# A change to a kernel

A Trainium2 kernel in raw Bass. Each change is traced through the code before it is run; then its result is given, and at the end why.

## The inputs

The reference program's inputs, by name, type and shape:

~~~text
x: float32 [50000, 128]
src: int32 [25000]
dst: int32 [25000]
edge_attr_128: float32 [25000, 128]
L0_gnn_u: float32 [64, 128]
L0_gnn_W0: float32 [128, 384]
L0_gnn_b0: float32 [128]
L0_gnn_W1: float32 [128, 128]
L0_gnn_b1: float32 [128]
L0_gnn_W2: float32 [128, 128]
L0_gnn_b2: float32 [128]
L0_gnn_g0: float32 [128]
L0_gnn_bt0: float32 [128]
L0_gnn_g1: float32 [128]
L0_gnn_bt1: float32 [128]
L0_gnn_g2: float32 [128]
L0_gnn_bt2: float32 [128]
~~~

## The kernel

This version passes the check below. Parts that the changes do not touch are left out, as marked.

~~~python
import math
import concourse.bass as bass
from concourse import mybir
from contextlib import ExitStack
def gnn_resnorm_kernel(nc, x, src, edge_attr, u, W0, b0, W1, b1, W2, b2, g0, bt0, g1, bt1, g2, bt2, table, out):
    fp32, bf16, fp16, i32 = mybir.dt.float32, mybir.dt.bfloat16, mybir.dt.float16, mybir.dt.int32
    ALU = mybir.AluOpType
    ACT = mybir.ActivationFunctionType
    AX = mybir.AxisListType.X
    N, D = x.shape
    E = edge_attr.shape[0]
    P = 128
    BI = 8
    BN = P * BI
    NBF = N // BN
    PL = (N - NBF * BN) // BI
    NB = NBF + 1
    NT = NB * BI
    HT = 4
    HC = HT * P
    NH = 2 * NB
    NHF = 2 * NBF
    ETF = E // P
    EPL = E - ETF * P
    NE = ETF + 1
    EBF = NE // BI
    EB = EBF + 1
    RW = D + 1
    SLOTS = P * NT
    ZT = 14
    ZP = 112
    ZB = (0,) + tuple(range(8, P // 2 + 1, 4))
    NZ = 2 * (len(ZB) - 1)
    EPS = 1e-5
    BEHIND = 7
    PART = 76
    BANKS = 8
    PER = 4
    RING = 4
    FAR = 4.0e7
    RG = NT // HT
    XBANK = (0, 3)
    XLAG = 3
    LEVEL = [min(P // 2, 4 * math.ceil((m + 5.5 * math.sqrt(m) + 3) / 4)) for m in ((b + 1) * BN / 2 / NT for b in range(EB))]
    PIECE = [LEVEL[b] // 4 - 2 for b in range(EB)]
    XH = 2 * EBF
    assert N % BI == 0 and NHF % BANKS == 0 and 0 < PL < P and 0 < EPL < P and HT * P == 512
    assert NE - EBF * BI == HT and EBF % RING == 0 and XH == NBF and NBF % PER == 0 and FAR > E * NT + SLOTS
    assert all((b - a) * NT % (ZP * ZT) == 0 for a, b in zip(ZB, ZB[1:]))
    x_full = x[0:NBF * BN, :].rearrange("(g p s i) f -> p s g (i f)", p=P, s=2, i=HT)
    x_last = x[NBF * BN:N, :].rearrange("(p s i) f -> p s (i f)", s=2, i=HT)
    o_full = out[0:NBF * BN, :].rearrange("(g p s i) f -> p s g (i f)", p=P, s=2, i=HT)
    o_last = out[NBF * BN:N, :].rearrange("(p s i) f -> p s (i f)", s=2, i=HT)
    e_full = edge_attr[0:ETF * P, :].rearrange("(p t) f -> p (t f)", p=P)
    e_last = edge_attr[ETF * P:E, :]
    src_full = src[0:ETF * P].rearrange("(p t) -> p t", p=P)
    src_last = src[ETF * P:E].rearrange("(p t) -> p t", t=1)
    tab = table[0:SLOTS, :].rearrange("(p j) c -> p (j c)", p=P)
    ctx = ExitStack()
    with ctx:
        def sb(name, shape, dt=fp32, where=ctx):
            return where.enter_context(nc.sbuf_tensor(name, shape, dt))
        def sem(name):
            return ctx.enter_context(nc.semaphore(name))
        ident = sb("ident", [P, P])
        lo1_row = sb("lo1_row", [P, P])
        W0aT = sb("W0aT", [P, P])
        vecs = sb("vecs", [P, 10])
        ones3 = sb("ones3", [3, P], bf16)
        stats = sb("stats", [P, NH, 6])
        agg = sb("agg", [P, 2])
        eps = sb("eps", [P, 1])
# ... lines 73 to 77 left out
        ovf = sb("ovf", [P, 1], i32)
        xr = sb("xr", [P, 4, HC])
        tabr = sb("tabr", [P, PER, HT * RW])
        stage = sb("stage", [P, 2, HC])
        oneh = sb("oneh", [P, 2, HC])
        h_last = tabr[:, 2:4, :].rearrange("p a c -> p (a c)")[:, 0:BI * PL]
        W1T, W2T = oneh[:, 0, 0:P], oneh[:, 0, P:2 * P]
        W1S, W2S = oneh[:, 0, 2 * P:3 * P], oneh[:, 0, 3 * P:4 * P]
        lnst = oneh[:, 1, 0:4 * HT * 6].rearrange("p (a i c) -> p a i c", a=2, i=2 * HT)
        lnm = oneh[:, 1, P:P + 4 * 5 * 2 * HT].rearrange("p (a k i) -> p a k i", a=4, k=5)
        ps = ctx.enter_context(nc.psum_tensor("ps", [P, 8, 512], fp32))
        sa = ExitStack()
        with sa:
# ... lines 91 to 100 left out
            before = sb("before", [P, P], bf16, sa)
# ... lines 102 to 114 left out
            most = sb("most", [P, EB * BI], fp32, sa)
            late = sb("late", [P, NE], fp32, sa)
            anylate = sb("anylate", [P, 1], bf16, sa)
            posI = sb("posI", [P, NE], i32, sa)
            zero = sb("zero", [ZP, ZT * RW], fp32, sa)
            wraw = sb("wraw", [P, 3, P], fp32, sa)
            vraw = sb("vraw", [10, P], fp32, sa)
            W0bT = sb("W0bT", [P, P], fp32, sa)
            W0cT = sb("W0cT", [P, P], fp32, sa)
            rcnt = sb("rcnt", [P, NT], fp32, sa)
            rsplit = sb("rsplit", [RG, 3, HC], bf16, sa)
            rleft = sb("rleft", [RG, HC], fp32, sa)
            xT_b = sb("xT_b", [P, HC], fp32, sa)
            tmax = sb("tmax", [P, 1], fp32, sa)
            f_e = sb("f_e", [P, D], fp32, sa)
# ... lines 130 to 134 left out
            f_kb = sb("f_kb", [P, P], fp32, sa)
            f_same = sb("f_same", [P, P], fp32, sa)
            f_earlier = sb("f_earlier", [P, P], fp32, sa)
            f_junk = sb("f_junk", [P, P], fp32, sa)
            f_old = sb("f_old", [P, RW], fp32, sa)
            f_new = sb("f_new", [P, RW], fp32, sa)
        h = sb("h", [P, NHF * HC])
        xT_places = (stage[:, 1, :], xT_b[:])
        rrow = xr[:, 2, :].bitcast(bf16).rearrange("p (a c) -> p a c", a=2)
        zbuf = xr[:, 3, :]
        r_rows = nc.dram_tensor("r_rows", (3, NT * P), bf16, kind="Internal").ap()
        w_in, v_in, src_in = sem("w_in"), sem("v_in"), sem("src_in")
        zero_done = [sem(f"zero_done{c}") for c in range(len(ZB) - 1)]
        scat_done = [sem(f"scat_done{i}") for i in range(RING)]
        e_in = [sem(f"e_in{i}") for i in range(4)]
        px_in = [sem(f"px_in{i}") for i in range(4)]
        px_T, px_Tc, px_M, px_Mc, lo1_ok = sem("px_T"), sem("px_Tc"), sem("px_M"), sem("px_Mc"), sem("lo1_ok")
        r_in = [sem("r_in0"), sem("r_in1")]
        rT_done, rsplit_ok, r_out, rb_done = sem("rT_done"), sem("rsplit_ok"), sem("r_out"), sem("rb_done")
        z_out, add_done, hx_ready, hp_ready = sem("z_out"), sem("add_done"), sem("hx_ready"), sem("hp_ready")
        x_in = [sem(f"x_in{i}") for i in range(4)]
        x2_in = [sem(f"x2_in{i}") for i in range(4)]
        tab_in = [sem(f"tab_in{i}") for i in range(4)]
        w12_in, w12T_done, w12_ok = sem("w12_in"), sem("w12T_done"), sem("w12_ok")
        out_w = [sem(f"out_w{i}") for i in range(4)]
        iota_ok, zero_ok, tri_ok, ident_ok, srcset = (
            sem("iota_ok"), sem("zero_ok"), sem("tri_ok"), sem("ident_ok"), sem("srcset"))
        wT_done, wT_ready, v_done, v_ready, b0_done, bias_ok = (
            sem("wT_done"), sem("wT_ready"), sem("v_done"), sem("v_ready"), sem("b0_done"), sem("bias_ok"))
        oh_ready, tri_done, rank_ready, cmp_done, pos_ready = (
            sem("oh_ready"), sem("tri_done"), sem("rank_ready"), sem("cmp_done"), sem("pos_ready"))
        eT_done, eT_ready, pj_done, rows_ready = sem("eT_done"), sem("eT_ready"), sem("pj_done"), sem("rows_ready")
        dve_s, ovf_ok, rcnt_ok = sem("dve_s"), sem("ovf_ok"), sem("rcnt_ok")
        posf_ok, late_ok, late_sum, dump_ok = sem("posf_ok"), sem("late_ok"), sem("late_sum"), sem("dump_ok")
        turn = sem("turn")
        act_turn = sem("act_turn")
        xT_done, xT_ready, mx_done, oh0_ready, mz_done, st0 = (
            sem("xT_done"), sem("xT_ready"), sem("mx_done"), sem("oh0_ready"), sem("mz_done"), sem("st0"))
        f_zero, f_in, f_got, f_done = sem("f_zero"), sem("f_in"), sem("f_got"), sem("f_done")
        f_T, f_Tc, f_P, f_Pc, f_keys, f_row, f_idx, f_C, f_sum, fch = (
            sem("f_T"), sem("f_Tc"), sem("f_P"), sem("f_Pc"), sem("f_keys"), sem("f_row"), sem("f_idx"), sem("f_C"),
            sem("f_sum"), sem("fch"))
        f_sameok = sem("f_sameok")
# ... lines 178 to 185 left out
        part_ok, wsc_ok = sem("part_ok"), sem("wsc_ok")
        y_ready, sum_done, res_ready, lnst_ok, lnv_ok, lnsd_ok, lnr_ok = (
            sem("y_ready"), sem("sum_done"), sem("res_ready"), sem("lnst_ok"), sem("lnv_ok"), sem("lnsd_ok"),
            sem("lnr_ok"))
        def wait(eng, s, n):
            if not (isinstance(n, int) and n <= 0):
                eng.wait_ge(s, n)
        def np_(q):
            return PL if isinstance(q, int) and q >= NHF else P
        def hcol(q):
            if isinstance(q, int) and q >= NHF:
                return h_last[:, (q - NHF) * HT * PL:(q - NHF + 1) * HT * PL]
            return h[:, bass.ds(q * HC, HC)] if not isinstance(q, int) else h[:, q * HC:(q + 1) * HC]
        def half_of(t, s):
            if isinstance(t, int):
                return t if t >= NHF else t // 2 + t % 2 * NBF
            return (t - s % 2) // 2 + s % 2 * NBF
        def has_x(t, s):
            return s % 2 == 0 or (isinstance(t, int) and t >= NHF)
        def xnum(t):
            return NBF + t - NHF if isinstance(t, int) and t >= NHF else t // 2
        def xtile(n):
            return n * 2 if not isinstance(n, int) or n <= NBF else NHF + n - NBF
        def split_index(t, s):
            return (t - s % 2) // 2
        def z_free(eng, t, s):
            if not (isinstance(t, int) and t < PER):
                eng.wait_ge(z_out if s % 2 else hx_ready, split_index(t - PER, s) + 1)
        def zcol(q):
            if isinstance(q, int):
                return xr[:, q, :] if q < PER else h[:, (q - PER) * HC:(q - PER + 1) * HC]
            return h[:, bass.ds((q - PER) * HC, HC)]
        def halves(eng, step, peel=1, per=PER):
            for q in range(peel * per):
                step(q, q % per)
            with eng.Fori(peel, NHF // per - 1) as it:
                for s in range(per):
                    step(it * per + s, s)
            for q in range(NHF - per, NH):
                step(q, q % per)
        def halves_in_two(eng, step, cut, between, peel=1):
            for q in range(peel * PER):
                step(q, q % PER)
            for a, b in ((peel, cut // PER), (cut // PER, NHF // PER - 1)):
                with eng.Fori(a, b) as it:
                    for s in range(PER):
                        step(it * PER + s, s)
                if b == cut // PER:
                    between()
            for q in range(NHF - PER, NH):
                step(q, q % PER)
        def dve_adds(s):
            return s % PER == 3
        def pair(q, s):
            return (q - s % 2) // 2
        def applied(eng, q):
            q, odd = q
            if not (isinstance(q, int) and q < 0):
                eng.wait_ge(lnv_ready if odd else lna_ready, (q - odd) // 2 + 1)
        def blocks(eng, step, peel=1):
            for b in range(peel * RING):
                step(b, b % RING)
            with eng.Fori(peel, EBF // RING) as it:
                for r_ in range(RING):
                    step(it * RING + r_, r_)
            step(EBF, EBF % RING)
        def last_block(b):
            return isinstance(b, int) and b == EBF
        def first_block(b):
            return isinstance(b, int) and b == 0
        def tiles_of(b):
            return HT if last_block(b) else BI
        def parts_of(b):
            return range(1) if last_block(b) else range(2)
        def tp(t):
            return EPL if isinstance(t, int) and t == ETF else P
        def scattered(r_):
            return 16 * (BI * len(range(r_, EBF, RING)) + (HT if r_ == EBF % RING else 0))
        def clear(eng, c, done):
            for a, b in ((ZB[c], ZB[c + 1]), (P - ZB[c + 1], P - ZB[c])):
                v = table[a * NT:b * NT, :].rearrange("(p k j) c -> p k (j c)", p=ZP, j=ZT)
                eng.dma_start(v, zero[:].unsqueeze(1).to_broadcast([ZP, (b - a) * NT // (ZP * ZT), ZT * RW])).then_inc(done, 16)
        def rebuild(eng, step):
            eng.wait_ge(ovf_ok, 1)
            full = eng.value_load(ovf[0:1, 0:1], min_val=0, max_val=1)
            with eng.If(full):
                with eng.Fori(0, ETF) as t:
                    step(t, P)
                step(ETF, EPL)
                eng.wait_ge(f_done, 16 * NE)
        block = ctx.enter_context(nc.Block())
        @block.sync
        def _(sp):
            sp.dma_start(srcI[:, 0:ETF], src_full).then_inc(src_in, 16)
            sp.wait_ge(srcset, 1)
            sp.dma_start(srcI[0:EPL, ETF:NE], src_last).then_inc(src_in, 16)
            sp.dma_start(wraw[:, 0:3, :].rearrange("p a b -> p (a b)"), W0).then_inc(w_in, 16)
            def load_edges(b, r):
                wait(sp, eT_done, 2 * (b - 3))
                if last_block(b):
                    sp.dma_start(er[:, r, 0:(HT - 1) * D], e_full[:, b * BN:b * BN + (HT - 1) * D]).then_inc(e_in[r], 16)
                    sp.dma_start(er[0:EPL, r, (HT - 1) * D:HT * D], e_last).then_inc(e_in[r], 16)
                else:
                    cols = (slice(b * BN, (b + 1) * BN) if isinstance(b, int) else bass.ds(b * BN, BN))
                    sp.dma_start(er[:, r, :], e_full[:, cols]).then_inc(e_in[r], 16)
            def load_px(i, s):
                wait(sp, px_T, i - 3)
                if isinstance(i, int):
                    sp.dma_start(xr[:, s, :], x_full[:, 1, i, :]).then_inc(px_in[s], 16)
                else:
                    sp.dma_start(xr[:, s, :], x_full[:, 1, bass.ds(i, 1), :]).then_inc(px_in[s], 16)
            def pieces(a, z):
                for c in range(a + 1, z + 1):
                    clear(sp, c, zero_done[c])
# ... lines 300 to 313 left out
            def feed(b, r_):
                i = 2 * (b - XLAG) + 4
                with_x = not (isinstance(b, int) and b < XLAG)
                if isinstance(b, int) and b + 3 < EB:
                    pieces(PIECE[b + 2], PIECE[b + 3])
                if with_x:
                    load_px(i, (2 * (r_ - XLAG) + 4) % PER)
                if not (isinstance(b, int) and b + RING >= EB):
                    load_edges(b + RING, r_)
                if with_x:
                    load_px(i + 1, (2 * (r_ - XLAG) + 5) % PER)
# ... lines 325 to 328 left out
            def load_x(n, s, free):
                wait(sp, xT_done, free)
                if isinstance(n, int) and n >= NBF:
                    sp.dma_start(xr[0:PL, s, :], x_last[:, n - NBF, :]).then_inc(x_in[s], 16)
                else:
                    g = slice(n, n + 1) if isinstance(n, int) else bass.ds(n, 1)
                    sp.dma_start(xr[:, s, :], x_full[:, 0, g, :]).then_inc(x_in[s], 16)
            def load_table(t, s):
                wait(sp, mz_done, t - 3)
                n = HT * RW
                cols = slice(t * n, (t + 1) * n) if isinstance(t, int) else bass.ds(t * n, n)
                sp.dma_start(tabr[:, s, :], tab[:, cols]).then_inc(tab_in[s], 16)
            def load_r(t, s):
                wait(sp, rb_done, t - 1)
                cols = slice(t * HC, (t + 1) * HC) if isinstance(t, int) else bass.ds(t * HC, HC)
                sp.dma_start(rrow[0:3, s % 2, :], r_rows[:, cols]).then_inc(r_in[s % 2], 16)
            sp.wait_ge(px_T, XH)
            load_x(0, 0, 0)
            load_x(1, 1, 0)
            sp.wait_ge(rsplit_ok, 1)
            for k in range(3):
                sp.dma_start(r_rows[k, :].rearrange("(a p l) -> p a l", a=HT, p=RG),
                             rsplit[:, k, :].rearrange("p (a l) -> p a l", a=HT)).then_inc(r_out, 16)
            for r_ in range(RING):
                sp.wait_ge(scat_done[r_], scattered(r_))
            def fetch(t, p):
                wait(sp, f_done, 16 * t)
                v = e_last if isinstance(t, int) else e_full[:, bass.ds(t * D, D)]
                sp.dma_start(f_e[0:p, :], v).then_inc(f_in, 16)
            rebuild(sp, fetch)
            sp.wait_ge(px_Mc, XH)
            sp.wait_ge(r_out, 48)
            load_table(0, 0)
# ... lines 362 to 368 left out
            def more(t, s):
                if not (isinstance(t, int) and t + PER >= NH):
                    load_r(t + PER, s)
                if not (isinstance(t, int) and t + PER >= NH):
                    load_table(t + PER, s)
                if s % 2 == 0 and not (isinstance(t, int) and t // 2 + 3 >= NBF + 2):
                    load_x(split_index(t, s) + 3, 1 - s // 2, split_index(t, s) + 2)
            for t in range(PER):
                more(t, t)
            with sp.Fori(1, NHF // PER - 2) as it:
                for s in range(PER):
                    more(it * PER + s, s)
            for t in range(NHF - 2 * PER, NH):
                more(t, t % PER)
            sp.wait_ge(mz_done, NHF + 1)
            sp.dma_start(tabr[:, 0, 0:P], W1).then_inc(w12_in, 16)
            sp.dma_start(tabr[:, 0, P:2 * P], W2).then_inc(w12_in, 16)
            def rows_of(full, last, q, k):
                if isinstance(q, int):
                    return last[:, q % 2, :] if q >= NHF else full[:, q // NBF, q % NBF, :]
                return full[:, k, bass.ds(q - k * NBF, 1), :]
            def load_x2(q, s, k=None):
                if not dve_adds(s):
                    wait(sp, sum_done, q - 3)
                elif not (isinstance(q, int) and q < PER):
                    sp.wait_ge(res_ready, (q - 3) // PER)
                sp.dma_start(zcol(q)[0:np_(q), :], rows_of(x_full, x_last, q, k)).then_inc(x2_in[s], 16)
            def store(q, s, k=None):
                applied(sp, (q, s % 2))
                sp.dma_start(rows_of(o_full, o_last, q, k), zcol(q)[0:np_(q), :]).then_inc(out_w[s], 16)
            sp.wait_ge(mz_done, NH)
            sp.wait_ge(add_done, NBF)
            for q in range(PER):
                load_x2(q, q)
            def move(q, s, k=None):
                if not (isinstance(q, int) and q + PER >= NH):
                    load_x2(q + PER, s, k)
                if not (isinstance(q, int) and q < BEHIND):
                    store(q - BEHIND, (s - BEHIND) % PER, k)
            for k in range(2):
                for q in range(k * NBF, k * NBF + 3 * PER):
                    move(q, q % PER)
                with sp.Fori(k * NBF // PER + 3, (k + 1) * NBF // PER - 1) as it:
                    for s in range(PER):
                        move(it * PER + s, s, k)
                for q in range((k + 1) * NBF - PER, (k + 1) * NBF):
                    move(q, q % PER)
            for q in range(NHF, NH + BEHIND):
                if q < NH:
                    move(q, q % PER)
                else:
                    store(q - BEHIND, (q - BEHIND) % PER)
            for s in range(PER):
                sp.wait_ge(out_w[s], 16 * len(range(s, NH, PER)))
        @block.gpsimd
        def _(pool):
            nc.gpsimd.memset(srcI[:, ETF:NE], 0).then_inc(srcset, 1)
            nc.gpsimd.iota(iot[:], [[1, NT]], base=0, channel_multiplier=0).then_inc(iota_ok, 1)
            nc.gpsimd.iota(pidx_i[:], [[0, 1]], base=0, channel_multiplier=1).then_inc(iota_ok, 1)
            nc.gpsimd.iota(dump_i[:], [[P, NE]], base=SLOTS, channel_multiplier=1).then_inc(dump_ok, 1)
            for b in range(EB):
                last = nc.gpsimd.memset(most[:, b * BI:(b + 1) * BI], LEVEL[b] - 0.5)
            last.then_inc(dump_ok, 1)
            for b in range(EB):
                for i in range(tiles_of(b)):
                    t = b * BI + i
                    if i == 0 and b == 0:
                        pool.wait_ge(zero_done[0], 32)
                    elif i == (HT if b == 0 else 0):
                        for c in range(PIECE[b - 1] + 1 if b else 1, PIECE[b] + 1):
                            pool.wait_ge(zero_done[c], 32)
                    if b == 0 and i % HT == 0:
                        pool.wait_ge(pos_ready, i // HT + 1)
                    elif i == 0:
                        pool.wait_ge(pos_ready, b + 2)
                    if i % HT == 0:
                        pool.wait_ge(rows_ready, t // HT + 1)
                    pool.indirect_dma_start(
                        out=table[:, :], out_offset=bass.IndirectOffsetOnAxis(ap=posI[0:tp(t), t:t + 1], axis=0),
                        in_=rows[0:tp(t), b % RING, i, :], in_offset=None).then_inc(scat_done[b % RING], 16)
            def gather_scatter(t, p):
                pool.wait_ge(f_zero, 16 * NZ)
                wait(pool, f_done, 16 * t)
                pool.wait_ge(f_idx, t + 1)
                pool.sem_inc(turn, 1)
                pool.indirect_dma_start(out=f_old[0:p, :], out_offset=None, in_=table[0:SLOTS, :],
                                        in_offset=bass.IndirectOffsetOnAxis(ap=f_get[0:p, 0:1], axis=0)).then_inc(f_got, 16)
                pool.wait_ge(f_sum, t + 1)
                pool.sem_inc(turn, 1)
                pool.indirect_dma_start(out=table[:, :], out_offset=bass.IndirectOffsetOnAxis(ap=f_put[0:p, 0:1], axis=0),
                                        in_=f_new[0:p, :], in_offset=None).then_inc(f_done, 16)
# ... lines 460 to 466 left out
            def add0(t, s):
                pool.wait_ge(z_out, split_index(t, s) + 1)
                pool.sem_inc(turn, 1)
                v = hcol(half_of(t, s))
                nc.gpsimd.tensor_tensor(v, v, zbuf, ALU.add).then_inc(add_done, 1)
            pool.wait_ge(px_Mc, XH)
            halves(pool, lambda t, s: None if has_x(t, s) else add0(t, s))
            def moments(k, r, last):
# ... lines 475 to 495 left out
            def shift(k, r, last):
                pn = PL if last else P
                pool.wait_ge(lnrs_ok, k + 1)
                pool.sem_inc(turn, 1)
                nc.gpsimd.tensor_tensor(lnm[0:pn, r, 4, :], lnm[0:pn, r, 0, :], lnm[0:pn, r, 3, :], ALU.mult).then_inc(lnr_ok, 1)
            def pairs(k, r):
                if not (isinstance(k, int) and k == 0):
                    shift(k - 1, (r - 1) % 4, False)
                moments(k, r, isinstance(k, int) and k == NBF)
# ... lines 505 to 512 left out
        def _(act):
# ... lines 514 to 517 left out
            def e_T(b, k):
                hf, n = 2 * b + k, (HT - 1) * P + tp(b * BI + HT - 1 if last_block(b) else b)
                act.wait_ge(eT_done, hf + 1)
                wait(act, pj_done, hf)
                nc.scalar.activation(stage[:, 0, 0:n], ps[:, 3, 0:n], ACT.Copy).then_inc(eT_ready, 1)
            def e_P(b, r_, k):
                hf = 2 * b + k
                if k == 0:
                    if not (isinstance(b, int) and b < RING):
                        act.wait_ge(scat_done[r_], 16 * BI * (b // RING) if isinstance(b, int) else (16 * BI // RING) * (b - r_))
                    n = tiles_of(b)
                    lo1 = lo1F[:, b * BI:b * BI + n] if isinstance(b, int) else lo1F[:, bass.ds(b * BI, BI)]
# ... lines 530 to 537 left out
            def x_T(i, s):
                act.wait_ge(px_T, i + 1)
                wait(act, px_M, i - 1)
                nc.scalar.activation(xT_places[s], ps[:, 4 + 3 * s, :], ACT.Copy).then_inc(px_Tc, 1)
            def x_P(i):
                act.wait_ge(px_M, i + 1)
                nc.scalar.activation(hcol(i + NBF), ps[:, 6, :], ACT.Copy).then_inc(px_Mc, 1)
            def block_copies(b, r_):
                past = lambda k: not (isinstance(b, int) and b < k)
# ... lines 547 to 572 left out
            def copies(t, p):
                act.wait_ge(f_T, t + 1)
                nc.scalar.activation(f_eT[:, 0:p], ps[:, 3, 0:p], ACT.Copy).then_inc(f_Tc, 1)
                act.wait_ge(f_P, t + 1)
                nc.scalar.activation(f_p[0:p, :], ps[0:p, 5, 0:D], ACT.Copy).then_inc(f_Pc, 1)
            rebuild(act, copies)
            def copy_xT(n, s, free):
                act.wait_ge(xT_done, n + 1)
                wait(act, mx_done, free)
                w = HT * np_(xtile(n))
                nc.scalar.activation(stage[:, s, 0:w], ps[:, XBANK[s], 0:w], ACT.Copy).then_inc(xT_ready, 1)
            def relu_x(t, s):
                act.wait_ge(mz_done, t + 1)
                w = HT * np_(t)
                nc.scalar.activation(hcol(half_of(t, s)), ps[:, 4 + s, 0:w], ACT.Relu, bias=bias[:, 0:1]).then_inc(hx_ready, 1)
            def take_z(t, s):
                act.wait_ge(mz_done, t + 1)
                if not (isinstance(t, int) and t < 2):
                    act.wait_ge(add_done, split_index(t - 2, s) + 1)
                nc.scalar.activation(zbuf, ps[:, 4 + s, :], ACT.Copy).then_inc(z_out, 1)
            def relu_p(t, s):
                act.wait_ge(add_done, split_index(t, s) + 1)
                if not isinstance(t, int):
                    act.sem_inc(act_turn, 1)
                v = hcol(half_of(t, s))
                nc.scalar.activation(v, v, ACT.Relu, bias=bias[:, 0:1]).then_inc(hp_ready, 1)
# ... lines 599 to 602 left out
            def layer0(t, s):
                some = lambda k: not (isinstance(t, int) and (t < k or t - k >= NH))
                if s % 2:
                    if not (isinstance(t, int) and t > NHF):
                        copy_xT((t + 3) // 2, (s + 3) // 2 % 2, (t + 1) // 2)
                    if some(1):
                        relu_x(t - 1, s - 1)
                else:
                    if some(1) and not (isinstance(t, int) and t > NHF):
                        take_z(t - 1, (s - 1) % PER)
                    if some(3):
                        relu_p(t - 3, (s - 3) % PER)
# ... lines 615 to 617 left out
            def bn_sqrt(l):
                act.wait_ge(agg_ok, l + 1)
                nc.scalar.activation(bn_std[:], bn_t[:], ACT.Sqrt).then_inc(std_ok, 1)
# ... lines 621 to 623 left out
                def layer(q, s):
                    act.wait_ge(mm[l], q + 1)
                    pn = np_(q)
                    nc.scalar.activation(hcol(q), ps[:, s, 0:HT * pn], ACT.Relu, bias=bias[:, l:l + 1]).then_inc(hr[l], 1)
# ... lines 628 to 631 left out
            def normalise(q, s):
                wait(act, sum_done, q - 1)
                pn = np_(q)
                nc.scalar.activation(stage[:, s % 2, 0:HT * pn], hcol(q), ACT.Identity,
                                     bias=bn_c[:, 2:3], scale=bn_a[:, 2:3]).then_inc(y_ready, 1)
            def ln_sqrt(q, s):
                act.wait_ge(lnv_ok, pair(q, s) + 1)
                pn, r = np_(q), s // 2
                nc.scalar.activation(lnm[0:pn, r, 2, :], lnm[0:pn, r, 1, :], ACT.Sqrt, bias=eps[0:pn, 0:1],
                                     scale=1.0 / D).then_inc(lnsd_ok, 1)
            def ln_apply(q, s):
                act.wait_ge(lnr_ok, pair(q, s) + 1)
                pn, r = np_(q), s // 2
                for j in range(HT):
                    c, i = slice(j * D, (j + 1) * D), s % 2 * HT + j
                    last = nc.scalar.activation(zcol(q)[0:pn, c], ps[0:pn, s, c], ACT.Identity,
                                                bias=lnm[0:pn, r, 4, i:i + 1], scale=lnm[0:pn, r, 3, i:i + 1])
                last.then_inc(lna_ready, 1)
            normalise(0, 0)
            def final(q, s):
                some = lambda k: not (isinstance(q, int) and (q < k or q - k >= NH))
                if s % 2 and some(5):
                    ln_sqrt(q - 5, (s - 5) % BANKS)
                if some(-1):
                    normalise(q + 1, (s + 1) % BANKS)
                if s % 2 == 0 and some(6):
                    ln_apply(q - 6, (s - 6) % BANKS)
# ... lines 659 to 662 left out
        def _(dve):
            chain = [0]
            def link(ins):
                chain[0] += 1
                ins.then_inc(dve_s, 1)
                dve.wait_ge(dve_s, chain[0])
# ... lines 669 to 684 left out
            def onehot(t, i):
                wait(dve, cmp_done, t - 3)
                r, p = i % 4, tp(t)
                sc = (lambda a: a[0:p, t:t + 1]) if isinstance(t, int) else (lambda a: a[:, bass.ds(t, 1)])
                nc.vector.tensor_scalar(ohh[0:p, r, :], hi_row[0:p, :], sc(hiF), None, ALU.is_equal)
                nc.vector.tensor_scalar(ohl[0:p, r, :], lo_row[0:p, :], sc(loF), None, ALU.is_equal).then_inc(oh_ready, 1)
            def select(t, i, r_):
                p = tp(t)
                dve.wait_ge(tri_done, t + 1)
                nc.vector.tensor_tensor_reduce(out=junk[0:p, i % 2, :], in0=ohh[0:p, i % 4, :], in1=ps[0:p, i % 2, 0:NT],
                                               scale=1.0, scalar=0.0, op0=ALU.mult, op1=ALU.add,
                                               accum_out=rank[0:p, r_ % 2, i:i + 1]).then_inc(rank_ready, 1)
            def slots(b, r_, k, i0=0, i1=BI, before_it=None):
                own = slice(i0, i1)
                cols = slice(b * BI + i0, b * BI + i1) if isinstance(b, int) else bass.ds(b * BI, BI)
# ... lines 700 to 702 left out
                if k == 0:
                    dve.wait_ge(rank_ready, b * BI + i1)
                    nc.vector.tensor_tensor(late[:, cols], got, most[:, cols], ALU.is_gt).then_inc(posf_ok, 1)
                    nc.vector.scalar_tensor_tensor(out=even(posf[:, own]), in0=even(got), scalar=float(NT),
# ... lines 707 to 740 left out
            slots(EBF - 1, (EBF - 1) % RING, 2)
            dve.wait_ge(pos_ready, EBF + 1)
            for k in range(3):
                slots(EBF, EBF % RING, k, 0, HT)
            link(nc.vector.tensor_reduce(tmax[:], late[:], axis=AX, op=ALU.max))
            nc.vector.tensor_copy(anylate[:], tmax[:]).then_inc(late_ok, 1)
            dve.wait_ge(cmp_done, NE)
            dve.wait_ge(late_sum, 1)
            nc.vector.tensor_scalar(ovf[:], ps[:, 3, 0:1], 0.5, None, ALU.is_gt).then_inc(ovf_ok, 1)
# ... lines 750 to 757 left out
            def merge(t, p):
                col = (lambda a: a[0:p, t:t + 1]) if isinstance(t, int) else (lambda a: a[:, bass.ds(t, 1)])
                def then(ins, k):
                    ins.then_inc(fch, 1)
                    dve.wait_ge(fch, t * 6 + k)
                wait(dve, f_done, 16 * t)
                key = f_key[0:p, 0:1]
                then(nc.vector.tensor_scalar(key, col(loF), float(NT), None, ALU.mult), 1)
# ... lines 766 to 781 left out
            def onehots(t, s):
                dve.wait_ge(tab_in[s], 16 * (t // PER + 1) if isinstance(t, int) else 4 * (t - s) + 16)
                dve.wait_ge(rb_done, t + 1)
                wait(dve, mz_done, t - 1)
                pn = np_(t)
                for j in range(HT):
                    c = slice(j * P, j * P + pn)
                    last = nc.vector.scalar_tensor_tensor(
                        out=oneh[:, s % 2, c], in0=lo1_row[:, 0:pn], scalar=tabr[:, s, j * RW + D:(j + 1) * RW],
                        in1=ps[:, 1 + s % 2, c], op0=ALU.is_equal, op1=ALU.mult)
                last.then_inc(oh0_ready, 1)
            def stat(l, q, i, ready, n=None):
                dve.wait_ge(ready, i + 1 if n is None else n)
                dst = stats[:, i, :] if isinstance(i, int) else stats[:, bass.ds(i, 1), :].rearrange("p a c -> p (a c)")
                nc.vector.bn_stats(dst, hcol(q)).then_inc(stl[l], 1)
            def gather_first(l, issued=PART):
                both = stats[:, PART - 1, :].rearrange("p (a c) -> p c a", a=2)
                dve.wait_ge(stl[l], issued)
                link(nc.vector.bn_aggr(agg[:], stats[:, 0:PART, :].rearrange("p a c -> p (a c)")))
                nc.vector.memset(both[:, 0, :], PART * HC / 2.0)
                nc.vector.tensor_copy(both[:, 1, :], agg[:, 0:1].to_broadcast([P, 2]))
                nc.vector.tensor_scalar(both[:, 2, :], agg[:, 1:2].to_broadcast([P, 2]), PART * HC / 2.0, None,
                                        ALU.mult).then_inc(part_ok, 1)
            def stat0(t, s):
                x_done = has_x(t, s)
                n = xnum(t) + 1 if x_done else split_index(t, s) + 1
                stat(0, half_of(t, s), t, hx_ready if x_done else hp_ready, n)
            def layer0(t, s):
                some = lambda k: not (isinstance(t, int) and (t < k or t - k >= NH))
                if some(-1):
                    onehots(t + 1, (s + 1) % PER)
                if s % 2 and some(3):
                    stat0(t - 3, (s - 3) % PER)
                if s % 2 == 0 and some(5):
                    stat0(t - 5, (s - 5) % PER)
            dve.wait_ge(px_Mc, XH)
            onehots(0, 0)
            L0_CUT = PART + 8
            halves_in_two(dve, layer0, L0_CUT, lambda: gather_first(0, L0_CUT - 4), peel=2)
            layer0(NH, NH % PER)
            stat0(NHF - 1, (NHF - 1) % PER)
            stat0(NHF, NHF % PER)
            stat0(NH - 1, (NH - 1) % PER)
            def batchnorm(l, W=None, WS=None):
                dve.wait_ge(stl[l], NH)
                dve.wait_ge(part_ok, l + 1)
                link(nc.vector.bn_aggr(agg[:], stats[:, PART - 1:NH, :].rearrange("p a c -> p (a c)")))
                nc.vector.tensor_scalar(bn_t[:], agg[:, 1:2], EPS, None, ALU.add).then_inc(agg_ok, 1)
                dve.wait_ge(std_ok, l + 1)
                link(nc.vector.reciprocal(bn_std[:], bn_std[:]))
                link(nc.vector.tensor_tensor(bn_a[:, l:l + 1], bn_std[:], vecs[:, 4 + 2 * l:5 + 2 * l], ALU.mult))
                if W is not None:
                    nc.vector.tensor_scalar(WS, W, bn_a[:, l:l + 1], None, ALU.mult).then_inc(wsc_ok, 1)
                link(nc.vector.tensor_tensor(bn_t[:], agg[:, 0:1], bn_a[:, l:l + 1], ALU.mult))
                nc.vector.tensor_tensor(bn_c[:, l:l + 1], vecs[:, 5 + 2 * l:6 + 2 * l], bn_t[:], ALU.subtract).then_inc(ac_ok, 1)
            dve.wait_ge(w12T_done, 1)
            nc.vector.tensor_copy(oneh[:, 0, 0:2 * P], ps[:, 0, 0:2 * P]).then_inc(w12_ok, 1)
            dve.wait_ge(w12_ok, 1)
            for l, W, WS in ((1, W1T, W1S), (2, W2T, W2S)):
                batchnorm(l - 1, W, WS)
                dve.wait_ge(bmm_ok, l)
                nc.vector.tensor_tensor(bias[:, l:l + 1], ps[:, 7, 0:1], vecs[:, 1 + l:2 + l], ALU.add).then_inc(fold_ok, 1)
                halves_in_two(dve, lambda q, s: stat(l, q, q, hr[l]), PART, lambda: gather_first(l))
            batchnorm(2)
            def residual(q, s):
                dve.wait_ge(sum_done, q + 1)
                dve.wait_ge(x2_in[s % PER], 16 * (q // PER + 1) if isinstance(q, int) else 4 * (q - s % PER) + 16)
                z = zcol(q)[0:np_(q), :]
                nc.vector.tensor_tensor(z, ps[0:np_(q), s, :], z, ALU.add).then_inc(res_ready, 1)
            def stats_may(q, s):
                if dve_adds(s):
                    dve.wait_ge(res_ready, (q - 3) // PER + 1)
                else:
                    dve.wait_ge(sum_done, q + 1)
                wait(dve, lnm1_ok, pair(q - 2, s))
            def ln_stats(q, s):
                pn = np_(q)
                z = zcol(q) if dve_adds(s) else ps[:, s, :]
                for j in range(HT):
                    last = nc.vector.bn_stats(lnst[0:pn, s // 2 % 2, s % 2 * HT + j, :], z[0:pn, j * D:(j + 1) * D])
                last.then_inc(lnst_ok, 1)
            def rstd(q, s):
                dve.wait_ge(lnsd_ok, pair(q, s) + 1)
                pn, r = np_(q), s // 2
                nc.vector.reciprocal(lnm[0:pn, r, 3, :], lnm[0:pn, r, 2, :]).then_inc(lnrs_ok, 1)
            def ln_apply(q, s):
                dve.wait_ge(lnr_ok, pair(q, s) + 1)
                pn, r = np_(q), s // 2
                for j in range(HT):
                    c, i = slice(j * D, (j + 1) * D), s % 2 * HT + j
                    v = zcol(q)[0:pn, c]
                    last = nc.vector.tensor_scalar(v, v if dve_adds(s) else ps[0:pn, s, c], lnm[0:pn, r, 3, i:i + 1], lnm[0:pn, r, 4, i:i + 1], ALU.mult, ALU.add)
                last.then_inc(lnv_ready, 1)
            def final(q, s):
                some = lambda k: not (isinstance(q, int) and (q < k or q - k >= NH))
                if dve_adds(s) and some(0):
                    residual(q, s)
                if some(0):
                    stats_may(q, s)
                if s % 2 and some(4):
                    ln_apply(q - 4, (s - 4) % BANKS)
                if s % 2 == 0 and some(4):
                    rstd(q - 4, (s - 4) % BANKS)
                if some(0):
                    ln_stats(q, s)
            halves(dve, final, per=BANKS)
            for q in range(NH, NH + 4):
                final(q, q % BANKS)
        @block.tensor
        def _(pe):
            def setup_w():
                pe.wait_ge(ident_ok, 1)
                pe.wait_ge(w_in, 16)
                for k in range(3):
                    last = nc.tensor.transpose(ps[:, 4, k * P:(k + 1) * P], wraw[:, k, :], ident[:])
                last.then_inc(wT_done, 1)
                pe.wait_ge(wT_ready, 1)
            def setup_v():
                pe.wait_ge(v_in, 160)
                pe.wait_ge(px_Tc, XH)
                nc.tensor.transpose(ps[:, 7, 0:10], vraw[:, :], ident[0:10, 0:10]).then_inc(v_done, 1)
                pe.wait_ge(v_ready, 1)
                nc.tensor.matmul(ps[:, 7, 16:17], W0cT[:], vecs[:, 0:1], start=True, stop=True).then_inc(b0_done, 1)
            def transpose_e(b, k, r_):
                hf = 2 * b + k
                if k == 0:
                    n = b // RING + (2 if last_block(b) else 1) if isinstance(b, int) else None
                    pe.wait_ge(e_in[r_], 16 * n if isinstance(b, int) else 4 * (b - r_) + 16)
                wait(pe, eT_ready, hf)
                for i in range(HT):
                    c, p = (k * HT + i) * D, tp(b * BI + i)
                    last = nc.tensor.transpose(ps[:, 3, i * P:i * P + p], er[0:p, r_, c:c + D], ident[0:p, 0:p])
                last.then_inc(eT_done, 1)
            def project_e(b, k, tiles=range(HT)):
                hf = 2 * b + k
                if 0 in tiles:
                    pe.wait_ge(eT_ready, hf + 1)
                    wait(pe, rows_ready, hf)
                for i in tiles:
                    p = tp(b * BI + i)
                    last = nc.tensor.matmul(ps[0:p, 5, i * D:(i + 1) * D], stage[:, 0, i * P:i * P + p], W0bT[:],
                                            start=True, stop=True)
                if HT - 1 in tiles:
                    last.then_inc(pj_done, 1)
            def transpose_x(i, s):
                pe.wait_ge(px_in[s], 16 * (i // PER + 1) if isinstance(i, int) else 4 * (i - s) + 16)
                wait(pe, px_Tc, i - 1)
                for j in range(HT):
                    last = nc.tensor.transpose(ps[:, 4 + 3 * (s % 2), j * P:(j + 1) * P], xr[:, s, j * D:(j + 1) * D], ident[:])
                last.then_inc(px_T, 1)
            def project_x(i, s, parts=range(2)):
                if 0 in parts:
                    pe.wait_ge(px_Tc, i + 1)
                    wait(pe, px_Mc, i)
                for k in parts:
                    c = slice(k * HC // 2, (k + 1) * HC // 2)
                    last = nc.tensor.matmul(ps[:, 6, c], W0aT[:], xT_places[s % 2][:, c], start=True, stop=True)
                if 1 in parts:
                    last.then_inc(px_M, 1)
            def rest(t, i):
                pe.wait_ge(rank_ready, t + 1)
                nc.tensor.matmul(ps[:, i % 2, 0:NT], notbefore[0:tp(t), :], ohh[0:tp(t), i % 4, :],
                                 start=False, stop=False, skip_group_check=True).then_inc(cmp_done, 1)
            def count(b, i):
                t = b * BI + i
                p, first = tp(t), isinstance(t, int) and t == 0
                pe.wait_ge(oh_ready, t + 1)
                nc.tensor.matmul(ps[0:p, i % 2, 0:NT], before[0:p, 0:p], ohh[0:p, i % 4, :],
                                 start=isinstance(t, int) and t < 2, stop=False, skip_group_check=True).then_inc(tri_done, 1)
                nc.tensor.matmul(ps[:, 2, 0:NT], ohl[0:p, i % 4, :], ohh[0:p, i % 4, :],
                                 start=first, stop=isinstance(t, int) and t == NE - 1, skip_group_check=True)
                if not first:
                    rest(t - 1, (i - 1) % BI)
# ... lines 955 to 994 left out
            pe.wait_ge(late_ok, 1)
            pe.wait_ge(eT_ready, 2 * EBF + 1)
            nc.tensor.matmul(ps[:, 3, 0:1], before[:], anylate[:], start=True, stop=False, skip_group_check=True)
            nc.tensor.matmul(ps[:, 3, 0:1], notbefore[:], anylate[:], start=False, stop=True,
# ... lines 999 to 1003 left out
            setup_v()
            pe.wait_ge(rows_ready, 2 * EBF + 1)
            pe.wait_ge(px_Mc, XH)
            def xT(n, s, free):
                pe.wait_ge(x_in[s], 16 * (n // 2 + 1) if isinstance(n, int) else 8 * (n - s) + 16)
                wait(pe, xT_ready, free)
                pn = np_(xtile(n))
                for j in range(HT):
                    last = nc.tensor.transpose(ps[:, XBANK[s], j * pn:(j + 1) * pn], xr[0:pn, s, j * D:(j + 1) * D],
                                               ident[0:pn, 0:pn])
                last.then_inc(xT_done, 1)
            def spread_r(t, s):
                pe.wait_ge(r_in[s % 2], 16 * (t // 2 + 1) if isinstance(t, int) else 8 * (t - s % 2) + 16)
                wait(pe, oh0_ready, t - 1)
                nc.tensor.matmul(ps[:, 1 + s % 2, :], ones3[:], rrow[0:3, s % 2, :], start=True, stop=True).then_inc(rb_done, 1)
            def mz(t, s):
# ... lines 1020 to 1032 left out
            def sums(t, p):
                pe.wait_ge(f_in, 16 * (t + 1))
                nc.tensor.transpose(ps[:, 3, 0:p], f_e[0:p, :], ident[0:p, 0:p]).then_inc(f_T, 1)
                pe.wait_ge(f_Tc, t + 1)
                nc.tensor.matmul(ps[0:p, 5, 0:D], f_eT[:, 0:p], W0bT[:], start=True, stop=True).then_inc(f_P, 1)
                pe.wait_ge(f_keys, t + 1)
                nc.tensor.matmul(ps[0:p, 6, 0:p], f_kb[0:p, 0:p], ident[0:p, 0:p], start=True, stop=True).then_inc(f_row, 1)
                pe.wait_ge(f_Pc, t + 1)
                pe.wait_ge(f_idx, t + 1)
                nc.tensor.matmul(ps[0:p, 7, 0:D], f_same[0:p, 0:p], f_p[0:p, :], start=True, stop=True).then_inc(f_C, 1)
# ... lines 1043 to 1049 left out
            def layer0(t, s):
                if not (isinstance(t, int) and t + 2 >= NH):
                    spread_r(t + 2, (s + 2) % PER)
                if s % 2 and not (isinstance(t, int) and t > NHF):
                    xT((t + 3) // 2, (s + 3) // 2 % 2, (t + 1) // 2)
                mz(t, s)
            halves(pe, layer0)
            pe.wait_ge(w12_in, 32)
            pe.wait_ge(xT_ready, NBF + 2)
            nc.tensor.transpose(ps[:, 0, 0:P], tabr[:, 0, 0:P], ident[:])
            nc.tensor.transpose(ps[:, 0, P:2 * P], tabr[:, 0, P:2 * P], ident[:]).then_inc(w12T_done, 1)
            pe.wait_ge(w12_ok, 1)
            for l, W, WS in ((1, W1T, W1S), (2, W2T, W2S)):
                pe.wait_ge(wsc_ok, l)
                def layer(q, s):
                    wait(pe, hr[l], q - 3)
                    pn = np_(q)
                    nc.tensor.matmul(ps[:, s, 0:HT * pn], WS, hcol(q), start=True, stop=True).then_inc(mm[l], 1)
                    if isinstance(q, int) and q == 0:
                        pe.wait_ge(ac_ok, l)
                        nc.tensor.matmul(ps[:, 7, 0:1], W, bn_c[:, l - 1:l], start=True, stop=True).then_inc(bmm_ok, 1)
                halves(pe, layer)
            pe.wait_ge(hr[2], NH)
            def total3(q, s):
                applied(pe, (q - BANKS, s % 2))
                pn = np_(q)
                if not dve_adds(s):
                    pe.wait_ge(x2_in[s % PER], 16 * (q // PER + 1) if isinstance(q, int) else 4 * (q - s % PER) + 16)
                    nc.tensor.matmul(ps[0:pn, s, :], ident[0:pn, 0:pn], zcol(q)[0:pn, :], start=True, stop=False,
                                     skip_group_check=True)
                pe.wait_ge(y_ready, q + 1)
                for j in range(HT):
                    y, dst = stage[:, s % 2, j * pn:(j + 1) * pn], ps[0:pn, s, j * P:(j + 1) * P]
                    if dve_adds(s):
                        last = nc.tensor.transpose(dst, y, ident[:])
                    else:
                        last = nc.tensor.matmul(dst, y, ident[:], start=False, stop=j == HT - 1, skip_group_check=True)
                last.then_inc(sum_done, 1)
            halves(pe, total3, per=BANKS)
_USED = ["x", "src", "edge_attr_128", "L0_gnn_u", "L0_gnn_W0", "L0_gnn_b0", "L0_gnn_W1", "L0_gnn_b1", "L0_gnn_W2", "L0_gnn_b2",
         "L0_gnn_g0", "L0_gnn_bt0", "L0_gnn_g1", "L0_gnn_bt1", "L0_gnn_g2", "L0_gnn_bt2"]
def kernel(**inputs):
    import numpy as _np
    import concourse.bacc as _bacc
    from concourse import mybir as _mybir
    from concourse.bass_utils import run_bass_kernel_spmd as _run
    nc = _bacc.Bacc("TRN2", target_bir_lowering=False, num_devices=1, dynamic_dma_scratch_size=2048)
    arrays, args = {}, []
    for name in _USED:
        a = _np.ascontiguousarray(inputs[name])
        arrays[f"in_{name}"] = a
        args.append(nc.dram_tensor(f"in_{name}", a.shape, _mybir.dt.from_np(a.dtype), kind="ExternalInput").ap())
    n = inputs["x"].shape[0]
    tiles = (n + 1023) // 1024 * 8
    table = nc.dram_tensor("edge_table", (128 * tiles + 128 * ((inputs["src"].shape[0] + 1023) // 1024 * 8), 129), _mybir.dt.float32, kind="Internal").ap()
    out = nc.dram_tensor("out", inputs["x"].shape, _mybir.dt.float32, kind="ExternalOutput").ap()
    gnn_resnorm_kernel(nc, *args, table, out)
    r = _run(nc, [arrays], core_ids=[0])
    return r.results[0]["out"]
~~~

## The check

Each version is built for the chip and then run in the instruction-level simulator with its race detector on. The run must end, and the outputs must be finite and agree with the reference within bounds. A version can fail by a data race, a semaphore race, a deadlock, NaN or inf, wrong values, a read of memory that it has not written, or a refusal by the build. The simulator fills memory that was never written with NaN and refuses most reads of bytes that still belong to an earlier tile.

## Change 1, to the kernel above

~~~diff
--- before.py
+++ after.py
@@ -33,6 +33,7 @@
     NZ = 2 * (len(ZB) - 1)
     EPS = 1e-5
     BEHIND = 7
+    AHEAD = 6
     PART = 76
     BANKS = 8
     PER = 4
@@ -45,7 +46,7 @@
     PIECE = [LEVEL[b] // 4 - 2 for b in range(EB)]
     XH = 2 * EBF
     assert N % BI == 0 and NHF % BANKS == 0 and 0 < PL < P and 0 < EPL < P and HT * P == 512
-    assert NE - EBF * BI == HT and EBF % RING == 0 and XH == NBF and NBF % PER == 0 and FAR > E * NT + SLOTS
+    assert NE - EBF * BI == HT and EBF % RING == 0 and XH == NBF and NBF % BANKS == 0 and FAR > E * NT + SLOTS
     assert all((b - a) * NT % (ZP * ZT) == 0 for a, b in zip(ZB, ZB[1:]))
     x_full = x[0:NBF * BN, :].rearrange("(g p s i) f -> p s g (i f)", p=P, s=2, i=HT)
     x_last = x[NBF * BN:N, :].rearrange("(p s i) f -> p s (i f)", s=2, i=HT)
@@ -153,7 +154,7 @@
         rT_done, rsplit_ok, r_out, rb_done = sem("rT_done"), sem("rsplit_ok"), sem("r_out"), sem("rb_done")
         z_out, add_done, hx_ready, hp_ready = sem("z_out"), sem("add_done"), sem("hx_ready"), sem("hp_ready")
         x_in = [sem(f"x_in{i}") for i in range(4)]
-        x2_in = [sem(f"x2_in{i}") for i in range(4)]
+        x2_in = [sem(f"x2_in{i}") for i in range(BANKS)]
         tab_in = [sem(f"tab_in{i}") for i in range(4)]
         w12_in, w12T_done, w12_ok = sem("w12_in"), sem("w12T_done"), sem("w12_ok")
         out_w = [sem(f"out_w{i}") for i in range(4)]
@@ -213,8 +214,12 @@
                 eng.wait_ge(z_out if s % 2 else hx_ready, split_index(t - PER, s) + 1)
         def zcol(q):
             if isinstance(q, int):
-                return xr[:, q, :] if q < PER else h[:, (q - PER) * HC:(q - PER + 1) * HC]
-            return h[:, bass.ds((q - PER) * HC, HC)]
+                if q < AHEAD:
+                    return xr[:, q, :] if q < PER else tabr[:, q - PER, 0:HC]
+                return h[:, (q - AHEAD) * HC:(q - AHEAD + 1) * HC]
+            return h[:, bass.ds((q - AHEAD) * HC, HC)]
+        def x2_there(eng, q, s):
+            eng.wait_ge(x2_in[s], 16 * (q // BANKS + 1) if isinstance(q, int) else 2 * (q - s) + 16)
         def halves(eng, step, peel=1, per=PER):
             for q in range(peel * per):
                 step(q, q % per)
@@ -388,10 +393,7 @@
                     return last[:, q % 2, :] if q >= NHF else full[:, q // NBF, q % NBF, :]
                 return full[:, k, bass.ds(q - k * NBF, 1), :]
             def load_x2(q, s, k=None):
-                if not dve_adds(s):
-                    wait(sp, sum_done, q - 3)
-                elif not (isinstance(q, int) and q < PER):
-                    sp.wait_ge(res_ready, (q - 3) // PER)
+                wait(sp, y_ready, q - AHEAD + 1)
                 sp.dma_start(zcol(q)[0:np_(q), :], rows_of(x_full, x_last, q, k)).then_inc(x2_in[s], 16)
             def store(q, s, k=None):
                 applied(sp, (q, s % 2))
@@ -400,22 +402,25 @@
             sp.wait_ge(add_done, NBF)
             for q in range(PER):
                 load_x2(q, q)
+            sp.wait_ge(w12T_done, 1)
+            for q in range(PER, AHEAD):
+                load_x2(q, q)
             def move(q, s, k=None):
-                if not (isinstance(q, int) and q + PER >= NH):
-                    load_x2(q + PER, s, k)
+                if not (isinstance(q, int) and q + AHEAD >= NH):
+                    load_x2(q + AHEAD, (s + AHEAD) % BANKS, k)
                 if not (isinstance(q, int) and q < BEHIND):
                     store(q - BEHIND, (s - BEHIND) % PER, k)
             for k in range(2):
-                for q in range(k * NBF, k * NBF + 3 * PER):
-                    move(q, q % PER)
-                with sp.Fori(k * NBF // PER + 3, (k + 1) * NBF // PER - 1) as it:
-                    for s in range(PER):
-                        move(it * PER + s, s, k)
-                for q in range((k + 1) * NBF - PER, (k + 1) * NBF):
-                    move(q, q % PER)
+                for q in range(k * NBF, k * NBF + 2 * BANKS):
+                    move(q, q % BANKS)
+                with sp.Fori(k * NBF // BANKS + 2, (k + 1) * NBF // BANKS - 1) as it:
+                    for s in range(BANKS):
+                        move(it * BANKS + s, s, k)
+                for q in range((k + 1) * NBF - BANKS, (k + 1) * NBF):
+                    move(q, q % BANKS)
             for q in range(NHF, NH + BEHIND):
                 if q < NH:
-                    move(q, q % PER)
+                    move(q, q % BANKS)
                 else:
                     store(q - BEHIND, (q - BEHIND) % PER)
             for s in range(PER):
@@ -845,7 +850,7 @@
             batchnorm(2)
             def residual(q, s):
                 dve.wait_ge(sum_done, q + 1)
-                dve.wait_ge(x2_in[s % PER], 16 * (q // PER + 1) if isinstance(q, int) else 4 * (q - s % PER) + 16)
+                x2_there(dve, q, s)
                 z = zcol(q)[0:np_(q), :]
                 nc.vector.tensor_tensor(z, ps[0:np_(q), s, :], z, ALU.add).then_inc(res_ready, 1)
             def stats_may(q, s):
@@ -884,7 +889,7 @@
                     rstd(q - 4, (s - 4) % BANKS)
                 if some(0):
                     ln_stats(q, s)
-            halves(dve, final, per=BANKS)
+            halves(dve, final, peel=2, per=BANKS)
             for q in range(NH, NH + 4):
                 final(q, q % BANKS)
         @block.tensor
@@ -1074,7 +1079,7 @@
                 applied(pe, (q - BANKS, s % 2))
                 pn = np_(q)
                 if not dve_adds(s):
-                    pe.wait_ge(x2_in[s % PER], 16 * (q // PER + 1) if isinstance(q, int) else 4 * (q - s % PER) + 16)
+                    x2_there(pe, q, s)
                     nc.tensor.matmul(ps[0:pn, s, :], ident[0:pn, 0:pn], zcol(q)[0:pn, :], start=True, stop=False,
                                      skip_group_check=True)
                 pe.wait_ge(y_ready, q + 1)
~~~

### Trace

1. The hunks, in order.
 - `AHEAD = 6` is added. The assert becomes `NBF % BANKS == 0`.
 - `x2_in` grows from 4 to 8 semaphores.
 - `zcol(q)`: q 0 to 3 in `xr`, q 4 and 5 in `tabr[:, 0:2, 0:HC]`, q ≥ 6 in `h` tile q-6 (was q-4). `x2_there` waits on `x2_in[s]` with period 8.
 - `load_x2`: the waits on `sum_done` and `res_ready` go; `y_ready >= q - 5` replaces both.
 - The prologue loads q 0 to 3, waits `w12T_done`, then loads 4 and 5.
 - `move` loads q+6 on semaphore (s+6)%8. The SP loops go to a period of 8 with two rounds peeled.
 - DVE `residual` and PE `total3` use `x2_there`. The DVE `final` loop peels two rounds.

2. Assert. `XH == NBF`, `XH = 2 * EBF` and `EBF % RING == 0` make NBF a multiple of 8. It holds. Four more semaphores leave the printed list under the 256 on the core, of which some are reserved.

3. Are the `tabr` places free? Slot 0 holds W1 and W2 in columns 0 to 255, read by the two PE transposes, the second of which increments `w12T_done`. SP waits for that before load 4. In-order matmul completion, as the Trainium skill's TensorE page gives it, covers the first transpose. Slot 1 last held table tile NHF+1, read by `onehots` before `mz` of that tile; `sp.wait_ge(mz_done, NH)` comes earlier. `h_last` is in `tabr[:, 2:4, :]`, and 512 of 516 columns of slots 0 and 1 do not reach it. This is closed.

4. Are the `h` places free? Load q writes `h` tile q-6. Its last reader is `normalise(q-6)`, whose increment takes `y_ready` to q-5, exactly the value waited for. Load 6 waits for 1, after `normalise(0)`. `bn_stats` on DVE has read everything before `batchnorm(2)` passes `stl[2] >= NH`. The wait of ACT on the resulting `ac_ok` lies among left-out lines; the change does not touch it. The last z tile, NH-1, goes to `h` tile NHF-5, which is in bounds.

5. Does a symbolic q ever reach a place below 6? The DVE loop now starts at q=16, so `ln_apply(q-4)` starts at 12. With one peeled round it would have been 4, which belongs to `tabr`; the new peel closes that. PE starts at 8, in `h`. SP starts at 16: the load is 22 and the store 9. The ACT loop call is left out. Its `ln_apply(q-6)` at q=8 would address z tile 2, which already needed a second peeled round under the old map; at 16 the first is 10, in `h`. No finding rests on that line.

6. `rows_of` with k. For k=0 the last loop round ends at q = NBF-9, so its load is NBF-3, still in the first half. For k=1 the loop starts at NBF+16 and its store is NBF+9, in the second half. Peeled calls use integer q and ignore k. Semaphore indices: load (q+6)%8; store (s-7)%4, with matching parity for `applied`. The store index agrees with the final `out_w` totals.

7. Can it deadlock? `move(q)` loads q+6 after `normalise(q)`, which needs `total3(q-2)`, whose x load was issued long before. `store(q-7)` needs `applied(q-7)`, reached by ACT in `final(q-1)` or by DVE in `final(q-3)`. These need totals up to about q-1 and loads already issued. `total3(q)` needs `applied(q-8)`, an older tile. At the end, loads stop at q+6 ≥ NH. No cycle shows.

8. `x2_there` values: q=3 gives 16, q=11 gives 32 on `x2_in[3]`. For a symbolic q=8m+s, 2·8m+16 = 16(m+1). The counts agree.

9. Can one `x2_in` semaphore have two loads in flight before the earlier one is waited for? Tiles q and q+8 share it. Take an even tile, q=2, with load 10. It waits `y_ready >= 5`, so `normalise(4)` has run. That waited `sum_done >= 3`, so `total3(2)` has finished, and `total3(2)` waited `x2_in[2] >= 16` on PE. It is closed exactly, and q=0, 1 and 5 close the same way.

10. Now a tile with `dve_adds`, q=3, and load 11. Load 11 is issued in `move(5)` and waits `y_ready >= 6`, that is, `normalise(5)`. That waited `sum_done >= 4`, that is, `total3(3)`. But `total3(3)` skips `x2_there` because of `if not dve_adds(s)`; it only waits `y_ready` and transposes. The sole wait for load 3 is in `residual(3)` on DVE: `sum_done >= 4`, then `x2_in[3] >= 16`.

11. Does another path place `residual(3)` before load 11? SP: `move(0)` to `move(5)` issue no store, since q < 7, so SP takes nothing from `lnv_ready` or `lna_ready`. ACT up to `normalise(5)`, in `final(4)`: `ln_sqrt` needs q ≥ 5, `ln_apply` needs q ≥ 6; neither has run. PE `total3(0)` to `total3(3)`: `applied` of a negative tile gives no wait. So nothing from DVE's final phase reaches SP.

12. A middle trip, q=19 and load 27, issued in `move(21)`. The preceding store is `store(13)` from `move(20)`, waiting `lnv_ready` for tile 13, done in DVE `final(17)`. `total3(19)` waited for tile 11, done in `final(15)`. ACT reached `normalise(21)` in `final(20)`; its latest `ln_sqrt`, for tile 14 in `final(19)`, depends on statistics of tiles 14 and 15. The newest ordered DVE step is in `final(17)`, while `residual(19)` is in `final(19)`. The hole is present in the steady state too.

13. Does issue on one SP queue order the completions? The Trainium skill's DMA page says completion is not FIFO per issuing engine and that two DMAs in flight on one semaphore can fill each other's count. So increments of load 11 may meet `x2_in[3] >= 16` while load 3 is unfinished, and `residual(3)` may then read `xr[:, 3, :]` early. The removed branch, `sp.wait_ge(res_ready, (q - 3) // PER)`, made the later load follow the residual; the new `y_ready` wait does not.

14. Does a data race come earlier? Destinations of loads are all distinct, and stores follow `applied`. PSUM bank reuse still goes through `applied(q - 8)`. The semaphore ambiguity is the only fault found, first at tiles 3 and 11, then at 7 and 15. It is unordered by the code on every schedule, though in a usual timing load 3 lands long before load 11 and the values would be right. The forecast is a semaphore race on `x2_in[3]`; the remaining chance of a pass is that the checker accepts the two increments as ordered by their timing or queue.

Verdict before the run: it fails with a semaphore race (chance of passing: 25 in 100).

### Result

The version failed with a semaphore race.

~~~text
SemaphoreRace: SP (I-461) increments semaphore 152:x2_in3 from 16 to 32 and is not ordered after DVE (I-5151)'s wait for it >= 16, which can be met by SP (I-446) (incremented it to 16) and also by this update: on hardware the wait may pass after either.
~~~

## Trying a fix

Steps 10 to 13 found it: I-461 is load 11, I-446 load 3, I-5151 the wait of `residual(3)` for 16 on `x2_in3`. Load q with `dve_adds` must follow `residual(q-8)`, whose `res_ready` count is (q-7)//4. `load_x2` is the one place that covers every such tile.

~~~diff
--- before.py
+++ after.py
@@ -395,4 +395,6 @@
             def load_x2(q, s, k=None):
                 wait(sp, y_ready, q - AHEAD + 1)
+                if dve_adds(s):
+                    wait(sp, res_ready, (q - 7) // PER)
                 sp.dma_start(zcol(q)[0:np_(q), :], rows_of(x_full, x_last, q, k)).then_inc(x2_in[s], 16)
             def store(q, s, k=None):
~~~

Load 11 now waits for `res_ready` 1, which `residual(3)` gives after its own wait; load 15 waits for 2, and loads 3 and 7 skip. For symbolic q the division is exact, as q is 3 modulo 4. The new risk is a deadlock, but `move(q-6)` waits for a residual two tiles older, which needs only totals and loads already issued. A fault hidden behind the first, perhaps near left-out lines, is the main doubt. Chance of passing: 88 in 100.

The patched version passed the check.

The run confirms that the patch cures the fault for this check; the patched version was not run on a chip. It gives up the freedom to issue a `dve_adds` load before the residual of tile q-8, and keeps the distance of six tiles. "must follow `residual(q-8)`" and "the one place" are too strong: `x2_there` on every tile in `total3` would order load 3's completion before load 11. No run tested that.

## Why change 1 failed

The deciding rule is in the message and also in the Trainium skill's DMA page: two DMAs in flight on one semaphore can fill each other's count, seen on trn2 as stale partitions. Before the change, `sp.wait_ge(res_ready, (q - 3) // PER)` with period 4 placed `residual(q-4)` before load q. A chip could let the residual read `xr[:, 3, :]` before load 3 has fully landed. That needs part of load 3 to be unfinished while increments of load 11 already arrive, and no run measured how often this happens.

The trace in hindsight. Step 10 decided the case, step 11 ruled out another path, and step 13 named the removed `res_ready` wait; these hold. One detail of step 5 is false: on DVE `ln_apply(q - 4)` runs only under `if s % 2`, so its first tile in the loop is 13 at q=17, not 12, and with one peeled round it would have been 5 at q=9, not 4. Tile 5 also lies in `tabr`, so the conclusion of that step stands. The result settles the doubt in step 14 whether the checker would take the two increments as ordered by timing or queue: it does not. Steps 4, 5 and 12 touch left-out lines (the ACT wait on `ac_ok`, the ACT loop call, `moments`), but the finding at tiles 3 and 11 does not rest on them. The patched version passed, so the check found no second fault behind the first.

To carry over. When a reuse wait for DMA loads is replaced by one on another engine's progress, check for each class of tile that the new wait follows some wait for the completion of the previous load on the same semaphore. It may be the consumer's own wait or another engine's wait for the same count. Tiles whose load is awaited by a different engine, here those with `dve_adds`, need their own check.
